# A change to a kernel

A Trainium2 kernel in Tile for eight cores. Each change is traced through the code before it is run; then its result is given, and at the end why.

## The inputs

From the reference program:

~~~python
kernel_name = 'mk_seq_postln_d1_jaxref_r4_5e6651'
_drawn_inputs = setup_float32
def setup_float32(seed: int=0):
    np.random.seed(seed)
    _w = jnp.asarray
    def _L0_attn_setup():
        import math
        import jax, jax.numpy as jnp
        import numpy as np
        B, S, DIM, HEADS = (1, 512, 256, 16)
        HEAD_DIM = DIM // HEADS
        key = jax.random.key(0)
        ks = jax.random.split(key, 6)
        scale = DIM ** (-0.5)
        x = jax.random.normal(ks[0], (B, S, DIM), jnp.float32)
        wq = jax.random.normal(ks[1], (DIM, DIM), jnp.float32) * scale
        wk = jax.random.normal(ks[2], (DIM, DIM), jnp.float32) * scale
        wv = jax.random.normal(ks[3], (DIM, DIM), jnp.float32) * scale
        wo = jax.random.normal(ks[4], (DIM, DIM), jnp.float32) * scale
        pope_bias = -jax.random.uniform(ks[5], (HEADS, HEAD_DIM), jnp.float32) * 3.0
        return {'x': x, 'wq': wq, 'wk': wk, 'wv': wv, 'wo': wo, 'pope_bias': pope_bias}
    _L0_attn_in = _L0_attn_setup()
    def _L0_ffn_setup():
        import math
        import jax, jax.numpy as jnp
        import numpy as np
        D_MODEL = 256
        D_HIDDEN = 1024
        N_EXPERTS = 8
        TOP_K = 2
        CAPACITY_FACTOR = 1.25
        key = jax.random.key(0)
        ks = jax.random.split(key, 8)
        s = 0.02
        x = jax.random.normal(ks[0], (4, 512, D_MODEL), dtype=jnp.float32)
        router_w = jax.random.normal(ks[1], (D_MODEL, N_EXPERTS), dtype=jnp.float32) * s
        router_b = jnp.zeros((N_EXPERTS,), dtype=jnp.float32)
        w1 = jax.random.normal(ks[2], (N_EXPERTS, D_MODEL, D_HIDDEN), dtype=jnp.float32) * s
        b1 = jnp.zeros((N_EXPERTS, D_HIDDEN), dtype=jnp.float32)
        w2 = jax.random.normal(ks[3], (N_EXPERTS, D_HIDDEN, D_MODEL), dtype=jnp.float32) * s
        b2 = jnp.zeros((N_EXPERTS, D_MODEL), dtype=jnp.float32)
        return {'x': x, 'router_w': router_w, 'router_b': router_b, 'w1': w1, 'b1': b1, 'w2': w2, 'b2': b2}
    _L0_ffn_in = _L0_ffn_setup()
    _d = {'L0_attn_x': _L0_attn_in['x'], 'L0_attn_wq': _L0_attn_in['wq'], 'L0_attn_wk': _L0_attn_in['wk'], 'L0_attn_wv': _L0_attn_in['wv'], 'L0_attn_wo': _L0_attn_in['wo'], 'L0_attn_pope_bias': _L0_attn_in['pope_bias'], 'L0_ffn_router_w': _L0_ffn_in['router_w'], 'L0_ffn_router_b': _L0_ffn_in['router_b'], 'L0_ffn_w1': _L0_ffn_in['w1'], 'L0_ffn_b1': _L0_ffn_in['b1'], 'L0_ffn_w2': _L0_ffn_in['w2'], 'L0_ffn_b2': _L0_ffn_in['b2']}
    _x0 = _d['L0_attn_x']
    _d['L0_attn_x'] = jax.random.normal(jax.random.fold_in(jax.random.key(0), 1), (4, 1024, 256), dtype=_x0.dtype)
    del _x0
    return _d
def setup_float32(seed=0):
    import zlib
    import numpy as np
    out = dict(_drawn_inputs(seed))
    spreads = {'L0_ffn_router_b': (0.0, 0.473), 'L0_ffn_b1': (0.0, 0.8), 'L0_ffn_b2': (0.0, 0.4)}
    factors = {}
    for name, (base, spread) in spreads.items():
        noise = np.random.default_rng([zlib.crc32(name.encode()), seed]).standard_normal(out[name].shape)
        drawn = base * np.exp(spread * noise) if base else spread * noise
        out[name] = jnp.asarray(drawn.astype(out[name].dtype))
    for name, factor in factors.items():
        out[name] = (out[name] * factor).astype(out[name].dtype)
    return out
def setup_inputs():
    return {k: jnp.asarray(v).astype(jnp.bfloat16) for k, v in setup_float32(0).items()}
~~~

## The kernel

This version passes the check below. Lines that stand in the diff are not repeated here, as marked.

~~~python
import math
import ml_dtypes
import numpy as np
import concourse.bass as bass
from concourse import mybir
# ... lines 6 to 11 stand in the diff
ENG = mybir.EngineType
S = 1024
NOWN = 512
NCH = 4
CS = 128
EPS = 1e-5
CAP = 640.0
def input_shard_spec():
    return {"L0_attn_x": (("core_a", "core_b"), None, None)}
def _tables():
    d = np.arange(16, dtype=np.float32)
    inv = np.float32(10000.0) ** (-(d / np.float32(16)))
    ang = (np.arange(S, dtype=np.float32)[:, None] * inv[None, :].astype(np.float32)).astype(np.float32)
    c = np.cos(ang.astype(np.float64)).T
    s = np.sin(ang.astype(np.float64)).T
    kt = np.concatenate([c, s], 0)
    t2 = np.concatenate([s, -c], 0)
    return np.tile(kt, (4, 1)), np.tile(t2, (4, 1))
def kernel(tc, ins, outs):
    nc = tc.nc
    bf = ml_dtypes.bfloat16
    x_in = ins["L0_attn_x"]
    out = outs[0]
    kt_np, t2_np = _tables()
    kt_d = nc.inline_tensor(kt_np.astype(bf), name="ktab")
    t2_d = nc.inline_tensor(t2_np.astype(bf), name="t2tab")
    cb = np.zeros((128, 128 * 3 + 128), np.float32)
    cb[:, 0:128] = np.eye(128)
    cb[:, 128:256] = np.triu(np.ones((128, 128)))
    cb[:, 256:384] = 1.0
    for p in range(128):
        h, cs, dd = p // 32, (p // 16) % 2, p % 16
        cb[h * 16 + dd, 384 + p] = 1.0
# ... lines 45 to 61 stand in the diff
    oth0 = nc.sync.snap(512 - half * 512)
    with (
        tc.sbuf_pool(name="const", bufs=1) as cp,
        tc.sbuf_pool(name="work", bufs=2) as wp,
        tc.sbuf_pool(name="pt", bufs=3) as pp,
        tc.psum_pool(name="ps", bufs=1) as ps,
    ):
        x_sb = cp.tile([128, 8, 256], BF, name="x_sb")
# ... lines 70 to 83 stand in the diff
        def tok(ap):
            return ap.rearrange("(t p) c -> p t c", p=128)
        nc.scalar.dma_start(out=cbt[:], in_=cb_d[:, :])
        nc.gpsimd.dma_start(out=pb64[:], in_=ins["L0_attn_pope_bias"][:, :].rearrange("(g h) d -> (h d) g", g=4))
        for i, n in ((1, "wk"), (0, "wq")):
            nc.scalar.dma_start(out=w_sb[:, i], in_=ins["L0_attn_" + n][:, :].rearrange("(t p) c -> p t c", p=128))
        nc.sync.dma_start(out=x_sb[:, 0:4], in_=tok(x_in[0, bass.ds(own0, 512), :]))
        nc.sync.dma_start(out=x_sb[:, 4:8], in_=tok(x_in[0, bass.ds(oth0, 512), :]))
        nc.sync.dma_start(out=t2t[:], in_=t2_d[:, bass.ds(own0, 512)])
# ... lines 93 to 106 stand in the diff
            nc.sync.dma_start(out=w2s[:, e], in_=ins["L0_ffn_w2"][e].rearrange("(j p) d -> p j d", p=128))
        ident = cbt[:, 0:128]
        tri = cbt[:, 128:256]
        ones_b = cbt[:, 256:384]
        iota8 = cft[:, 0:8]
        ones_f = cft[:, 72:200]
        V_sb = [cp.tile([128, 2, 16, 17], BF, name="V_sb%d" % i) for i in range(4)]
        for v in V_sb:
            nc.gpsimd.memset(v[:, :, :, 16:17], 1.0)
        zrow = cp.tile([128, 272], BF, name="zrow")
        nc.gpsimd.memset(zrow[:], 0.0)
        neghalf = cp.tile([128, 1], F32, name="neghalf")
# ... lines 119 to 135 stand in the diff
            return t
        def stile():
            t = ps.tile([128, 2, 512], F32, tag="s", bufs=2, name="s")
# ... lines 139 to 145 stand in the diff
            nc.vector.tensor_scalar(th[:], pbp[:, 0:4], -2.0 * math.pi, 0.0, ALU.max, ALU.min)
            nc.vector.tensor_scalar(th[:], th[:], math.pi, None, ALU.add)
            nc.vector.tensor_scalar(th[:], th[:], math.pi, -math.pi, ALU.min, ALU.max)
            sn = cp.tile([128, 4], F32, name="sn")
            sh = cp.tile([128, 4], F32, name="sh")
            nc.scalar.activation(sn[:], th[:], ACTF.Sin)
# ... lines 152 to 176 stand in the diff
                tp = mtile(BF)
                for cc in range(2):
                    for t in range(4):
                        tr(tp[:, cc * 512 + t * 128 : cc * 512 + t * 128 + 128], x_sb[:, hf * 4 + t, cc * 128 : cc * 128 + 128], ident)
                nc.vector.tensor_copy(xT[hf][:, 0], tp[:, 0:512])
                nc.scalar.copy(xT[hf][:, 1], tp[:, 512:1024])
# ... lines 183 to 202 stand in the diff
                    for cc in range(2):
                        o = cc * 256 + oc * 128
                        tr(tp[:, o : o + 128], w_sb[:, 2 + w, oc, cc * 128 : cc * 128 + 128], ident)
                nc.vector.tensor_copy(dst[:].rearrange("p a b -> p (a b)"), tp[:, 0:512])
            def vproj(t2):
                vp = mtile()
                for k in range(2):
                    t = t2 * 2 + k
                    hf, tt = t // 4, t % 4
                    for cc in range(2):
                        mm(vp[:, k * 256 : k * 256 + 256], lhsT=xT[hf][:, cc, tt * 128 : tt * 128 + 128], rhs=wvT[:, cc], start=(cc == 0), stop=(cc == 1))
                nc.vector.tensor_copy(
# ... lines 215 to 236 stand in the diff
                mv = wp.tile([128, 2], F32, name="mv")
                nc.vector.bn_aggr(mv[:], st[:])
                ve = wp.tile([128, 1], F32, name="ve")
                nc.vector.tensor_scalar(ve[:], mv[:, 1:2], EPS, None, ALU.add)
                rs = wp.tile([128, 1], F32, name="rs")
                nc.gpsimd.tensor_tensor(rs[:], ve[:], neghalf[:], ALU.pow)
                nc.vector.tensor_scalar(dst, src, mv[:, 0:1], rs[:], ALU.subtract, ALU.mult)
            ops = {}
            st_t = {}
            fillers = []
            def qk(i):
                c, g, t0 = sets[i]
                sp = stile()
                st_t[i] = sp
                for r in range(2):
                    t = t0 * 2 + r
                    mm(sp[:, r], lhsT=ke[g][:, t * 128 : t * 128 + 128], rhs=qez[g][:, c].rearrange("p h s -> p (h s)"), start=True, stop=True)
            def pv(i, pt):
                c, g, t0 = sets[i]
                if c not in ops:
                    ops[c] = ps.tile([128, 16, 17], F32, tag="o", bufs=1, name="op")
                    mm(ops[c][:].rearrange("p a b -> p (a b)"), lhsT=zrow[:, 0:128], rhs=zrow[:], start=True, stop=False, skip_group_check=True)
                op = ops[c]
                for r in range(2):
                    for h in range(4):
                        mm(
                            op[:, g * 4 + h, :],
                            lhsT=pt[:, r, h * 128 : h * 128 + 128],
                            rhs=V_sb[t0][:, r, g * 4 + h, :],
                            start=False,
                            stop=(g == 3 and t0 == 3 and r == 1 and h == 3),
                            skip_group_check=True,
                        )
            def attn_step(i):
                if i == 0:
                    qk(0)
                pt = pp.tile([128, 2, 512], BF, name="pt")
                nc.scalar.activation(pt[:].rearrange("p a b -> p (a b)"), st_t[i][:].rearrange("p a b -> p (a b)"), ACTF.Exp, scale=0.25)
                if i + 1 < len(sets):
                    qk(i + 1)
                pv_i = (i, pt)
                return pv_i
            def finish(c, op):
                rc = wp.tile([128, 16], F32, name="rc")
                nc.vector.reciprocal(rc[:], op[:, :, 16])
                on = wp.tile([128, 16, 16], BF, name="on")
                nc.vector.tensor_tensor(on[:], op[:, :, 0:16], rc[:].unsqueeze(2).broadcast_to([128, 16, 16]), ALU.mult)
                yield
                tp = mtile(BF)
                onf = on[:].rearrange("p a b -> p (a b)")
                for cc in range(2):
                    tr(tp[:, cc * 128 : cc * 128 + 128], onf[:, cc * 128 : cc * 128 + 128], ident)
                oT = wp.tile([128, 2, 128], BF, name="oT")
                nc.vector.tensor_copy(oT[:].rearrange("p a b -> p (a b)"), tp[:, 0:256])
                yield
                ap_ = mtile()
                for cc in range(2):
                    mm(ap_[:, 0:256], lhsT=oT[:, cc], rhs=woT[:, cc], start=(cc == 0), stop=(cc == 1))
# ... lines 295 to 312 stand in the diff
                i8 = wp.tile([128, 8], U32, name="i8")
                nc.vector.max(m8[:], lg[:])
                nc.vector.max_index(i8[:], m8[:], lg[:])
                i8f = wp.tile([128, 8], F32, name="i8f")
                nc.vector.tensor_copy(i8f[:], i8[:])
# ... lines 318 to 420 stand in the diff
            nc.vector.tensor_reduce(base[:], bs[:].rearrange("p a b -> p b a"), AX.X, ALU.add)
# ... lines 422 to 439 stand in the diff
                inc = cc_.remote_dma_broadcast_einops(yall[:], yb[:].rearrange("p a b -> p (a b)"), remote_sem=cc_.sems[0], repeat="R p f -> S p R f")
                cc_.wait_inc(cc_.sems[0], inc, acquire=[yall[:]])
            for r in range(8):
                b, hf = r // 2, r % 2
                eng = nc.sync if r % 2 == 0 else nc.scalar
                eng.dma_start(out=out[b, hf * 512 : hf * 512 + 512, :].rearrange("(c p) d -> p c d", p=128), in_=yall[:, r].rearrange("p (c d) -> p c d", c=NCH))
~~~

## The check

Each version is built for the chip and then run in the instruction-level simulator with its race detector on. The run must end, and the outputs must be finite and agree with the reference within bounds. A version can fail by a data race, a semaphore race, a deadlock, NaN or inf, wrong values, a read of memory that it has not written, or a refusal by the build. The simulator fills memory that was never written with NaN and refuses most reads of bytes that still belong to an earlier tile. Tile gives a tile its slot at its first write; tiles of one tag take their slots in the order in which the code first writes them, while other ready work may be reordered; a deadlock over slots is found when the kernel is built. The race detector takes semaphore waits and drains, with what follows from them, as order. Queue order serves between TensorE's matmuls and transposes, except in the row-tile case below; on another engine it does not order a compute instruction's write after an earlier compute instruction's read, whatever the distance. It also counts as data races, when nothing orders them, two engines on one PSUM bank and 32-partition quadrant, reads included; two matmuls from different row tiles of one tiling mode into one bank and quadrant; and two Pool instructions in which different Q7 cores both read or both write the same 16 partitions, the cores being counted from each operand's start partition. A wait on an engine's compute instruction covers its earlier compute instructions. Most reads of SBUF or PSUM bytes last written under another tensor's name are refused, padding included.

## Change 1, to the kernel above

~~~diff
--- before.py
+++ after.py
@@ -6,6 +6,7 @@
 F32 = mybir.dt.float32
 BF = mybir.dt.bfloat16
 U32 = mybir.dt.uint32
+I32 = mybir.dt.int32
 ACTF = mybir.ActivationFunctionType
 ALU = mybir.AluOpType
 AX = mybir.AxisListType
@@ -45,17 +46,17 @@
     cb_d = nc.inline_tensor(cb.astype(bf), name="cbf")
     cf = np.zeros((128, 8 + 64 + 128), np.float32)
     cf[:, 0:8] = np.arange(8)
-    cf[:, 8] = 0
     cf[:, 72:200] = 1.0
+    it_d = nc.inline_tensor(np.tile(np.arange(1, 257, dtype=np.float32), (128, 1)).astype(bf), name="iota256")
     cf_d = nc.inline_tensor(cf, name="cf32")
     pm = np.zeros((8, 128, 8), np.float32)
     for r in range(8):
         pm[r, :, :r] = 1.0
     pm_d = nc.inline_tensor(pm, name="pmask")
-    sel = np.zeros((128, 8, 128), np.float32)
+    sel = np.zeros((128, 8, 256), np.float32)
     for e in range(8):
         sel[e, e, :] = 1.0
-    sel_d = nc.inline_tensor(sel.reshape(128, 1024).astype(bf), name="selrow")
+    sel_d = nc.inline_tensor(sel.reshape(128, 2048).astype(bf), name="selrow")
     pid = nc.sync.partition_id()
     half = nc.sync.snap(pid % 2)
     own0 = nc.sync.snap(half * 512)
@@ -70,14 +71,15 @@
         cbt = cp.tile([128, 512], BF, name="cbt")
         cft = cp.tile([128, 200], F32, name="cft")
         pmt = cp.tile([128, 8], F32, name="pmt")
-        selt = cp.tile([128, 8, 128], BF, name="selt")
+        selt = cp.tile([128, 8, 256], BF, name="selt")
+        iot = cp.tile([128, 256], BF, name="iot")
         w_sb = cp.tile([128, 4, 2, 256], BF, name="w_sb")
         ktab = cp.tile([128, 1024], BF, name="ktab_s")
         t2t = cp.tile([128, 512], BF, name="t2_s")
         pb64 = cp.tile([64, 4], BF, name="pb64")
         rw = cp.tile([128, 2, 8], BF, name="rw")
         rb = cp.tile([1, 8], BF, name="rb")
-        b1n = cp.tile([64, 128], BF, name="b1n")
+        b1p = cp.tile([128, 1024], BF, name="b1p")
         b2p = cp.tile([128, 256], BF, name="b2p")
         w1s = cp.tile([128, 8, 2, 1024], BF, name="w1s")
         w2s = cp.tile([128, 8, 8, 256], BF, name="w2s")
@@ -93,14 +95,16 @@
         nc.sync.dma_start(out=ktab[:, 0:512], in_=kt_d[:, bass.ds(own0, 512)])
         nc.sync.dma_start(out=ktab[:, 512:1024], in_=kt_d[:, bass.ds(oth0, 512)])
         for i, n in ((2, "wv"), (3, "wo")):
-            nc.scalar.dma_start(out=w_sb[:, i], in_=ins["L0_attn_" + n][:, :].rearrange("(t p) c -> p t c", p=128))
+            nc.gpsimd.dma_start(out=w_sb[:, i], in_=ins["L0_attn_" + n][:, :].rearrange("(t p) c -> p t c", p=128))
         nc.sync.dma_start(out=rw[:], in_=ins["L0_ffn_router_w"][:, :].rearrange("(t p) e -> p t e", p=128))
         nc.sync.dma_start(out=rb[:], in_=ins["L0_ffn_router_b"][:].unsqueeze(0))
         nc.sync.dma_start(out=cft[:], in_=cf_d[:, :])
         nc.sync.dma_start(out=pmt[:], in_=pm_d[bass.ds(pid, 1), :, :].rearrange("a p e -> (a p) e"))
         nc.sync.dma_start(out=selt[:], in_=sel_d[:, :].rearrange("p (e t) -> p e t", e=8))
-        nc.sync.dma_start(out=b1n[:], in_=ins["L0_ffn_b1"][:, :].rearrange("e (j p) -> (e j) p", p=128))
-        nc.gpsimd.memset(b2p[:], 0.0)
+        nc.sync.dma_start(out=iot[:], in_=it_d[:, :])
+        nc.vector.memset(b1p[:], 0.0)
+        nc.vector.memset(b2p[:], 0.0)
+        nc.sync.dma_start(out=b1p[0:8, :], in_=ins["L0_ffn_b1"][:, :])
         nc.sync.dma_start(out=b2p[0:8, :], in_=ins["L0_ffn_b2"][:, :])
         for e in range(8):
             nc.sync.dma_start(out=w1s[:, e], in_=ins["L0_ffn_w1"][e].rearrange("(t p) h -> p t h", p=128))
@@ -119,17 +123,18 @@
         nc.gpsimd.memset(neghalf[:], -0.5)
         econst = cp.tile([128, 8], F32, name="econst")
         nc.gpsimd.memset(econst[:], math.e)
-        wqd = cp.tile([128, 2, 16, 2, 16], BF, name="wqd")
-        wkd = cp.tile([128, 2, 16, 2, 16], BF, name="wkd")
+        wd2 = cp.tile([128, 2, 2, 16, 2, 16], BF, name="wd2")
+        wqd, wkd = wd2[:, 0], wd2[:, 1]
         wvT = cp.tile([128, 2, 256], BF, name="wvT")
         woT = cp.tile([128, 2, 256], BF, name="woT")
-        xT = [cp.tile([128, 2, 512], BF, name="xT%d" % i) for i in range(2)]
-        qtab = [cp.tile([128, 512], BF, name="qtab%d" % g) for g in range(4)]
+        xTa = cp.tile([128, 2, 2, 512], BF, name="xTa")
+        xT = [xTa[:, i] for i in range(2)]
+        qta = cp.tile([128, 4, 512], BF, name="qta")
+        qtab = [qta[:, g] for g in range(4)]
         qez = [cp.tile([128, NCH, 4, 128], BF, name="qez%d" % g) for g in range(4)]
         for g in range(4):
-            nc.gpsimd.memset(qez[g][:], 0.0)
+            nc.vector.memset(qez[g][:], 0.0)
         ke = [cp.tile([128, 1024], BF, name="ke%d" % g) for g in range(4)]
-        b1T = cp.tile([128, 64], F32, name="b1T")
         def mtile(dt=F32):
             n = 512 if dt == F32 else 1024
             t = ps.tile([128, n], dt, tag="m", bufs=3, name="m")
@@ -139,7 +144,7 @@
             return t
         mm = nc.tensor.matmul
         tr = nc.tensor.transpose
-        with tc.manual_schedule(engines={ENG.PE, ENG.Activation}):
+        with tc.manual_schedule(engines={ENG.PE, ENG.Activation, ENG.DVE}):
             pbp = mtile()
             mm(pbp[:, 0:4], lhsT=cbt[0:64, 384:512], rhs=pb64[:], start=True, stop=True)
             th = cp.tile([128, 4], F32, name="th")
@@ -152,25 +157,21 @@
             nc.scalar.activation(sh[:], th[:], ACTF.Sin, scale=0.5)
             sinb = cp.tile([128, 4], F32, name="sinb")
             cosb = cp.tile([128, 4], F32, name="cosb")
-            nc.vector.tensor_scalar(sinb[:], sn[:], -1.0, None, ALU.mult)
-            nc.vector.tensor_tensor(cosb[:], sh[:], sh[:], ALU.mult)
-            nc.vector.tensor_scalar(cosb[:], cosb[:], 2.0, -1.0, ALU.mult, ALU.add)
-            for g in range(4):
-                eng = nc.vector if g == 0 else nc.gpsimd
-                qs = wp.tile([128, 512], BF, name="qs%d" % min(g, 1))
+            def qtabs(g):
+                eng = nc.vector if g in (0, 2) else nc.gpsimd
+                qs = wp.tile([128, 512], BF, name="qs%d" % (g % 2))
                 eng.tensor_scalar(qs[:], t2t[:], sinb[:, g : g + 1], None, ALU.mult)
-                if g == 0:
-                    eng.scalar_tensor_tensor(qtab[g][:], ktab[:, 0:512], cosb[:, g : g + 1], qs[:], ALU.mult, ALU.add)
-                else:
-                    eng.tensor_scalar(qtab[g][:], ktab[:, 0:512], cosb[:, g : g + 1], None, ALU.mult)
-                    eng.tensor_tensor(qtab[g][:], qtab[g][:], qs[:], ALU.add)
+                eng.tensor_scalar(qtab[g], ktab[:, 0:512], cosb[:, g : g + 1], None, ALU.mult)
+                eng.tensor_tensor(qtab[g], qtab[g], qs[:], ALU.add)
+            dmy = cp.tile([128, 1], F32, name="dmy")
+            nc.scalar.activation(dmy[:], neghalf[:], ACTF.Softplus)
             for w, dst in ((1, wkd), (0, wqd)):
                 tp = mtile(BF)
                 for oc in range(2):
                     for cc in range(2):
                         tr(tp[:, cc * 256 + oc * 128 : cc * 256 + oc * 128 + 128], w_sb[:, w, oc, cc * 128 : cc * 128 + 128], ident)
                 src = tp[:, 0:512].rearrange("p (a b) -> p a b", b=16)
-                d2 = dst[:].rearrange("p a b c d -> p (a b) c d")
+                d2 = dst.rearrange("p a b c d -> p (a b) c d")
                 nc.vector.tensor_copy(d2[:, :, 0, :], src)
                 nc.scalar.copy(d2[:, :, 1, :], src)
             for hf in range(2):
@@ -183,20 +184,29 @@
             def proj(dst, wd, g, hf):
                 for cc in range(2):
                     mm(dst, lhsT=wd[:, cc, g * 4 : g * 4 + 4].rearrange("p a b c -> p (a b c)"), rhs=xT[hf][:, cc], start=(cc == 0), stop=(cc == 1))
-            def qkgroup(g):
+            nc.vector.tensor_scalar(sinb[:], sn[:], -1.0, None, ALU.mult)
+            nc.vector.tensor_tensor(cosb[:], sh[:], sh[:], ALU.mult)
+            nc.vector.tensor_scalar(cosb[:], cosb[:], 2.0, -1.0, ALU.mult, ALU.add)
+            for g in range(4):
+                qtabs(g)
+            km, qm = {}, {}
+            def kproj(g):
                 kp = stile()
                 proj(kp[:, 0], wkd, g, 0)
                 proj(kp[:, 1], wkd, g, 1)
-                km = wp.tile([128, 1024], BF, name="km")
-                nc.scalar.activation(km[:], kp[:].rearrange("p a b -> p (a b)"), ACTF.Softplus)
-                nc.vector.tensor_tensor(ke[g][:], km[:], ktab[:], ALU.mult)
+                km[g] = wp.tile([128, 1024], BF, tag="km", bufs=3, name="km")
+                nc.scalar.activation(km[g][:], kp[:].rearrange("p a b -> p (a b)"), ACTF.Softplus)
+            def qproj(g):
                 qp = mtile()
                 proj(qp[:], wqd, g, 0)
-                qm = wp.tile([128, 512], BF, name="qm")
-                nc.scalar.activation(qm[:], qp[:], ACTF.Softplus)
+                qm[g] = wp.tile([128, 512], BF, tag="qm", bufs=4, name="qm")
+                nc.scalar.activation(qm[g][:], qp[:], ACTF.Softplus)
+            def kmul(g):
+                nc.vector.tensor_tensor(ke[g][:], km[g][:], ktab[:], ALU.mult)
+            def qmul(g):
                 for h in range(4):
                     r = slice(h * 32, h * 32 + 32)
-                    nc.vector.tensor_tensor(qez[g][r, :, h, :], qm[r, :].rearrange("p (c s) -> p c s", c=NCH), qtab[g][r, :].rearrange("p (c s) -> p c s", c=NCH), ALU.mult)
+                    nc.vector.tensor_tensor(qez[g][r, :, h, :], qm[g][r, :].rearrange("p (c s) -> p c s", c=NCH), qtab[g][r, :].rearrange("p (c s) -> p c s", c=NCH), ALU.mult)
             def wvo(w, dst):
                 tp = mtile(BF)
                 for oc in range(2):
@@ -215,22 +225,39 @@
                     V_sb[t2][:, :, :, 0:16].rearrange("p a h d -> p (a h) d"),
                     vp[:].rearrange("p (ah d) -> p ah d", d=16),
                 )
-            def b1prep():
-                tp = mtile(BF)
-                tr(tp[:, 0:64], b1n[:], ident[0:64, 0:64])
-                nc.vector.tensor_copy(b1T[:], tp[:, 0:64])
-            qkgroup(0)
-            wvo(0, wvT)
-            qkgroup(1)
-            qkgroup(2)
-            qkgroup(3)
+            for g in range(4):
+                kproj(g)
+                qproj(g)
+                if g == 0:
+                    wvo(0, wvT)
+                    kmul(0)
+                    qmul(0)
+                else:
+                    kmul(g)
+                if g == 1:
+                    vproj(0)
             x1 = cp.tile([128, NCH, 256], F32, name="x1")
-            x1T = cp.tile([128, NCH, 2, 128], BF, name="x1T")
-            acc = [cp.tile([128, NCH, 256], F32, name="acc%d" % k) for k in range(2)]
+            x1b = [cp.tile([128, 256], BF, name="x1b%d" % c) for c in range(NCH)]
             ohs = [cp.tile([128, NCH, 8], F32, name="oh%d" % k) for k in range(2)]
-            goh = [cp.tile([128, NCH, 8], F32, name="goh%d" % k) for k in range(2)]
+            gk = cp.tile([128, NCH, 2], F32, name="gk")
             maskb = cp.tile([128, NCH, 8], BF, name="maskb")
             posl = cp.tile([128, NCH, 8], F32, name="posl")
+            posp = [cp.tile([128, 8], F32, name="posp%d" % c) for c in range(NCH)]
+            cntp = [cp.tile([128, 8], F32, name="cntp%d" % p) for p in range(2)]
+            offs = [cp.tile([128, 8], F32, name="offs%d" % p) for p in range(2)]
+            nreg = [cp.tile([1, 16], I32, name="nreg%d" % p) for p in range(2)]
+            sel = [cp.tile([128, 8, 256], BF, name="sel%d" % t) for t in range(2)]
+            selk = [cp.tile([128, 2, 512], BF, name="selk%d" % t) for t in range(2)]
+            selT = cp.tile([128, 2, 2, 4, 128], BF, name="selT")
+            xs = [cp.tile([128, 2, 256], BF, name="xs%d" % i) for i in range(2)]
+            hb = [cp.tile([128, 8, 256], BF, name="hb%d" % e) for e in range(4)]
+            hb.append(w_sb[:].rearrange("p a b c -> p (a b c)").rearrange("p (j n) -> p j n", j=8))
+            hb.append(xTa[:].rearrange("p a b c -> p (a b c)").rearrange("p (j n) -> p j n", j=8))
+            hb.append(wd2[:].rearrange("p a b c d e -> p (a b c d e)").rearrange("p (j n) -> p j n", j=8))
+            hb.append(qta[:].rearrange("p a b -> p (a b)").rearrange("p (j n) -> p j n", j=8))
+            yT = cp.tile([128, 2, 768], BF, name="yT")
+            osl = cp.tile([128, 4, 256], BF, name="osl")
+            ysv = cp.tile([128, 2, 2, 256], BF, name="ysv")
             def layernorm(dst, src):
                 st = wp.tile([128, 6], F32, name="st")
                 nc.vector.bn_stats(st[:], src)
@@ -295,18 +322,18 @@
                 res = wp.tile([128, 256], F32, name="res")
                 nc.vector.tensor_tensor(res[:], ap_[:, 0:256], x_sb[:, c], ALU.add)
                 layernorm(x1[:, c], res[:])
-                x1b = wp.tile([128, 256], BF, name="x1b")
-                nc.vector.tensor_copy(x1b[:], x1[:, c])
+                nc.vector.tensor_copy(x1b[c][:], x1[:, c])
                 yield
                 tp = mtile(BF)
                 for cc in range(2):
-                    tr(tp[:, cc * 128 : cc * 128 + 128], x1b[:, cc * 128 : cc * 128 + 128], ident)
-                nc.vector.tensor_copy(x1T[:, c].rearrange("p a b -> p (a b)"), tp[:, 0:256])
+                    tr(tp[:, cc * 128 : cc * 128 + 128], x1b[c][:, cc * 128 : cc * 128 + 128], ident)
+                x1T = wp.tile([128, 2, 128], BF, name="x1T")
+                nc.vector.tensor_copy(x1T[:].rearrange("p a b -> p (a b)"), tp[:, 0:256])
                 yield
                 lp = mtile()
                 mm(lp[:, 0:8], lhsT=ones_b[0:1, :], rhs=rb[:], start=True, stop=False)
                 for cc in range(2):
-                    mm(lp[:, 0:8], lhsT=x1T[:, c, cc], rhs=rw[:, cc], start=False, stop=(cc == 1))
+                    mm(lp[:, 0:8], lhsT=x1T[:, cc], rhs=rw[:, cc], start=False, stop=(cc == 1))
                 lg = wp.tile([128, 8], F32, name="lg")
                 nc.vector.tensor_copy(lg[:], lp[:, 0:8])
                 m8 = wp.tile([128, 8], F32, name="m8")
@@ -318,103 +345,203 @@
                 for k in range(2):
                     nc.vector.tensor_scalar(ohs[k][:, c], iota8, i8f[:, k : k + 1], None, ALU.is_equal)
                 nc.vector.tensor_tensor(maskb[:, c], ohs[0][:, c], ohs[1][:, c], ALU.add)
+                yield
+                p, t = c // 2, c % 2
+                pq = mtile()
+                mm(pq[:, 0:8], lhsT=tri, rhs=maskb[:, c], start=True, stop=(t == 0))
+                if t == 1:
+                    mm(pq[:, 0:8], lhsT=ones_b, rhs=maskb[:, c - 1], start=False, stop=True)
+                    pc = mtile()
+                    mm(pc[:, 0:8], lhsT=ones_b, rhs=maskb[:, c - 1], start=True, stop=False)
+                    mm(pc[:, 0:8], lhsT=ones_b, rhs=maskb[:, c], start=False, stop=True)
+                nc.vector.tensor_copy(posp[c][:], pq[:, 0:8])
+                if t == 1:
+                    nc.vector.tensor_copy(cntp[p][:], pc[:, 0:8])
+                    nc.vector.tensor_scalar(nreg[p][:, 0:8], cntp[p][0:1, :], 1.0, None, ALU.max)
+                    nc.vector.memset(offs[p][:, 0:1], 0.0)
+                    for e in range(7):
+                        nc.vector.tensor_tensor(offs[p][:, e + 1 : e + 2], offs[p][:, e : e + 1], cntp[p][:, e : e + 1], ALU.add)
+                    nc.vector.tensor_copy(nreg[p][:, 8:16], offs[p][0:1, :])
+                posm = wp.tile([128, 8], F32, name="posm")
+                nc.vector.tensor_tensor(posm[:], posp[c][:], maskb[:, c], ALU.mult)
+                for e in range(8):
+                    nc.vector.tensor_scalar(sel[t][:, e], iot[:], posm[:, e : e + 1], None, ALU.is_equal)
+                yield
                 ls = wp.tile([128, 8], F32, name="ls")
-                nc.vector.tensor_scalar(ls[:], lg[:], m8[:, 0:1], None, ALU.subtract)
+                nc.vector.tensor_scalar(ls[:], m8[:], m8[:, 0:1], None, ALU.subtract)
                 ge = wp.tile([128, 8], F32, name="ge")
                 nc.gpsimd.tensor_tensor(ge[:], econst[:], ls[:], ALU.pow)
+                if p == 1:
+                    nc.vector.tensor_tensor(posl[:, c], posp[c][:], cntp[0][:], ALU.add)
+                else:
+                    nc.vector.tensor_copy(posl[:, c], posp[c][:])
+                if t == 1:
+                    for tt in range(2):
+                        cc = c - 1 + tt
+                        gsl = wp.tile([128, 8], F32, name="gsl")
+                        nc.vector.tensor_tensor(gsl[:], posp[cc][:], offs[p][:], ALU.add)
+                        for k in range(2):
+                            gm = wp.tile([128, 8], F32, name="gm")
+                            nc.vector.tensor_tensor(gm[:], gsl[:], ohs[k][:, cc], ALU.mult)
+                            gi = wp.tile([128, 2], F32, name="gi")
+                            nc.vector.tensor_reduce(gi[:, 0:1], gm[:], AX.X, ALU.add)
+                            nc.vector.tensor_scalar(gi[:, 1:2], gi[:, 0:1], -256.0, None, ALU.add)
+                            for q in range(2):
+                                nc.vector.tensor_scalar(selk[tt][:, k, q * 256 : q * 256 + 256], iot[:], gi[:, q : q + 1], None, ALU.is_equal)
                 gs = wp.tile([128, 1], F32, name="gs")
                 nc.vector.tensor_reduce(gs[:], ge[:], AX.X, ALU.add)
                 nc.vector.reciprocal(gs[:], gs[:])
+                nc.vector.tensor_scalar(gk[:, c], ge[:, 0:2], gs[:, 0:1], None, ALU.mult)
+            pe_sh, dv_sh, ac_sh, dv_off = {}, {}, {}, {}
+            def regs(p):
+                one, two, s256 = {}, {}, {}
+                for e in range(8):
+                    n = nc.tensor.value_load(nreg[p][0:1, e : e + 1], min_val=1, max_val=256)
+                    pe_sh[p, e] = nc.tensor.shape_register(p * 8 + e)
+                    nc.tensor.move_shape([pe_sh[p, e]], [[(1, n)]])
+                for e in range(8):
+                    n = nc.vector.value_load(nreg[p][0:1, e : e + 1], min_val=1, max_val=256)
+                    dv_sh[p, e] = nc.vector.shape_register(p * 8 + e)
+                    nc.vector.move_shape([dv_sh[p, e]], [[(1, n), (256, 2)]])
+            def aregs(p, rows):
+                for e in range(8):
+                    n = nc.scalar.value_load(nreg[p][0:1, e : e + 1], min_val=1, max_val=256)
+                    ac_sh[p, e] = nc.scalar.shape_register(p * 8 + e)
+                    nc.scalar.move_shape([ac_sh[p, e]], [[(1, n), (256, rows)]])
+            def compact(p, e):
+                sh = pe_sh[p, e]
+                xp = mtile()
+                x3 = xp[:].rearrange("p (a b) -> p a b", a=2)
+                for dh in range(2):
+                    for t in range(2):
+                        mm(x3[:, dh].shape_from_register(sh), lhsT=x1b[p * 2 + t][:, dh * 128 : dh * 128 + 128], rhs=sel[t][:, e].shape_from_register(sh), start=(t == 0), stop=(t == 1))
+                nc.vector.tensor_copy(xs[e % 2][:].shape_from_register(dv_sh[p, e]), x3.shape_from_register(dv_sh[p, e]))
+            def mm1_(p, e, j, o):
+                sh = pe_sh[p, e]
+                for cc in range(2):
+                    mm(o.shape_from_register(sh), lhsT=w1s[:, e, cc, j * 128 : j * 128 + 128], rhs=xs[e % 2][:, cc].shape_from_register(sh), start=(cc == 0), stop=False)
+                mm(o.shape_from_register(sh), lhsT=b1p[:, j * 128 : j * 128 + 128], rhs=selt[:, e].shape_from_register(sh), start=False, stop=True)
+            def mm1(p, e, jp):
+                hp = mtile()
+                h3 = hp[:].rearrange("p (a b) -> p a b", a=2)
+                for a in range(2):
+                    mm1_(p, e, jp * 2 + a, h3[:, a])
+                nc.vector.tensor_copy(hb[e][:, jp * 2 : jp * 2 + 2].shape_from_register(dv_sh[p, e]), h3.shape_from_register(dv_sh[p, e]))
+            def gelu0(p):
+                aregs(p, 8)
+                for e in range(8):
+                    nc.scalar.activation(hb[e][:, 0:8].shape_from_register(ac_sh[p, e]), hb[e][:, 0:8].shape_from_register(ac_sh[p, e]), ACTF.Gelu)
+            def mm1g(p, e, jq):
+                hp = stile()
+                h4 = hp[:].rearrange("p a (b n) -> p (a b) n", b=2)
+                for a in range(4):
+                    mm1_(p, e, jq * 4 + a, h4[:, a])
+                nc.scalar.activation(hb[e][:, jq * 4 : jq * 4 + 4].shape_from_register(ac_sh[p, e]), h4.shape_from_register(ac_sh[p, e]), ACTF.Gelu)
+            yps = {}
+            def mm2(p, e, dh):
+                sh = pe_sh[p, e]
+                if dh == 0:
+                    yps[e] = mtile()
+                y3 = yps[e][:].rearrange("p (a b) -> p a b", a=2)
+                for j in range(8):
+                    mm(y3[:, dh].shape_from_register(sh), lhsT=w2s[:, e, j, dh * 128 : dh * 128 + 128], rhs=hb[e][:, j].shape_from_register(sh), start=(j == 0), stop=False)
+                mm(y3[:, dh].shape_from_register(sh), lhsT=b2p[:, dh * 128 : dh * 128 + 128], rhs=selt[:, e].shape_from_register(sh), start=False, stop=True)
+                if dh == 1:
+                    off = nc.vector.value_load(nreg[p][0:1, 8 + e : 9 + e], min_val=0, max_val=512)
+                    nc.vector.tensor_copy(yT[:, :, bass.ds(off, 256)], y3)
+            def selTr(p, t):
+                tp = mtile(BF)
                 for k in range(2):
-                    nc.vector.scalar_tensor_tensor(goh[k][:, c], ge[:], gs[:, 0:1], ohs[k][:, c], ALU.mult, ALU.mult)
-                yield
-                pq = mtile()
-                mm(pq[:, 0:8], lhsT=tri, rhs=maskb[:, c], start=True, stop=(c == 0))
-                for c2 in range(c):
-                    mm(pq[:, 0:8], lhsT=ones_b, rhs=maskb[:, c2], start=False, stop=(c2 == c - 1))
-                nc.vector.tensor_copy(posl[:, c], pq[:, 0:8])
-            hbuf = {}
-            def mm1(c, e, hf):
-                if c not in hbuf:
-                    hbuf[c] = wp.tile([128, 8, 8, 128], BF, name="hb")
-                hb = hbuf[c]
-                mp = mtile()
-                for j in range(4):
-                    for cc in range(2):
-                        jj = hf * 4 + j
-                        mm(mp[:, j * 128 : j * 128 + 128], lhsT=w1s[:, e, cc, jj * 128 : jj * 128 + 128], rhs=x1T[:, c, cc], start=(cc == 0), stop=(cc == 1))
-                lo = e * 8 + hf * 4
-                nc.vector.tensor_tensor(
-                    hb[:, e, hf * 4 : hf * 4 + 4, :],
-                    mp[:].rearrange("p (j t) -> p j t", j=4),
-                    b1T[:, lo : lo + 4].unsqueeze(2).broadcast_to([128, 4, 128]),
-                    ALU.add,
-                )
-            def gelu(c):
-                hb = hbuf[c]
-                for q in range(4):
-                    v = hb[:, q * 2 : q * 2 + 2].rearrange("p a b c -> p (a b c)")
-                    nc.scalar.activation(v, v, ACTF.Gelu)
-            def mm2(c, e):
-                hb = hbuf[c]
-                mp = mtile()
-                mm(mp[:, 0:256], lhsT=selt[:, e], rhs=b2p[:], start=True, stop=False)
-                for j in range(8):
-                    mm(mp[:, 0:256], lhsT=hb[:, e, j], rhs=w2s[:, e, j], start=False, stop=(j == 7))
+                    for b in range(4):
+                        o = (k * 4 + b) * 128
+                        tr(tp[:, o : o + 128], selk[t][:, k, b * 128 : b * 128 + 128], ident)
+                nc.vector.tensor_copy(selT[:, t].rearrange("p a b c -> p (a b c)"), tp[:, :])
+            def ytr(p):
+                tp = mtile(BF)
+                for b in range(4):
+                    for dh in range(2):
+                        o = b * 256 + dh * 128
+                        tr(tp[:, o : o + 128], yT[:, dh, b * 128 : b * 128 + 128], ident)
+                nc.vector.tensor_copy(osl[:].rearrange("p a b -> p (a b)"), tp[:, :])
+            def uncomp(p, t):
+                yp = mtile()
                 for k in range(2):
-                    if e == 0:
-                        nc.vector.tensor_scalar(acc[k][:, c], mp[:, 0:256], goh[k][:, c, e : e + 1], None, ALU.mult)
-                    else:
-                        nc.vector.scalar_tensor_tensor(acc[k][:, c], mp[:, 0:256], goh[k][:, c, e : e + 1], acc[k][:, c], ALU.mult, ALU.add)
+                    for b in range(4):
+                        mm(yp[:, k * 256 : k * 256 + 256], lhsT=selT[:, t, k, b], rhs=osl[:, b], start=(b == 0), stop=(b == 3))
+                return yp
+            def uncomp_save(p, t):
+                yp = uncomp(p, t)
+                nc.vector.tensor_copy(ysv[:, t].rearrange("p a b -> p (a b)"), yp[:])
             sets = [(c, g, t0) for c in range(NCH) for g in range(4) for t0 in range(4)]
             fill = []
-            pre = [lambda t2=t2: vproj(t2) for t2 in range(4)]
-            misc = [lambda: wvo(1, woT), b1prep]
             gen = None
             for i in range(len(sets)):
                 c, k = i // 16, i % 16
                 pvi = attn_step(i)
-                if c == 0 and k < 4:
-                    pre[k]()
-                elif c == 0 and misc:
-                    misc.pop(0)()
-                if c > 0:
-                    left = 16 - k
+                if c == 0:
+                    if k in (0, 1, 2):
+                        vproj(k + 1)
+                    if k in (2, 5, 8):
+                        qmul(1 + (k - 2) // 3)
+                    if k == 10:
+                        wvo(1, woT)
+                if gen is not None and k >= 1:
+                    try:
+                        next(gen)
+                    except StopIteration:
+                        gen = None
+                        if c == 2:
+                            regs(0)
+                            fill += [lambda e=e: compact(0, e) for e in range(1)]
+                            for e in range(8):
+                                if e < 7:
+                                    fill.append(lambda e=e: compact(0, e + 1))
+                                fill += [lambda e=e, j=j: mm1(0, e, j) for j in range(4)]
+                                if e % 4 == 3:
+                                    fill.append(lambda e=e: selTr(0, e // 4))
+                if fill:
+                    left = len(sets) - i
                     for _ in range(-(-len(fill) // left)):
                         fill.pop(0)()
-                    if gen is not None and k % 1 == 0:
-                        try:
-                            next(gen)
-                        except StopIteration:
-                            gen = None
-                            fill += [lambda c=c, e=e, hf=hf: mm1(c - 1, e, hf) for e in range(8) for hf in range(2)]
                 pv(*pvi)
                 if k == 15:
                     gen = finish(c, ops[c])
                     next(gen)
-                    if c >= 1:
-                        gelu(c - 1)
-                        fill += [lambda c=c, e=e: mm2(c - 1, e) for e in range(8)]
+            gelu0(0)
+            fill = [lambda e=e, dh=dh: mm2(0, e, dh) for e in range(8) for dh in range(2)]
             for _ in gen:
-                pass
-            c = NCH - 1
-            fill += [lambda c=c, e=e, hf=hf: mm1(c, e, hf) for e in range(8) for hf in range(2)]
-            cnt_p = mtile()
-            for c in range(NCH):
-                mm(cnt_p[:, 0:8], lhsT=ones_b, rhs=maskb[:, c], start=(c == 0), stop=(c == NCH - 1))
+                for _ in range(3):
+                    if fill:
+                        fill.pop(0)()
             cnt = cp.tile([128, 8], F32, name="cnt")
-            nc.vector.tensor_copy(cnt[:], cnt_p[:, 0:8])
+            nc.vector.tensor_tensor(cnt[:], cntp[0][:], cntp[1][:], ALU.add)
             allc = cp.tile([1, 8, 8], F32, name="allc")
             with tc.collective(replica_groups=[list(range(8))], shared_outs=[allc[:]], sems=1) as cc_:
                 inc = cc_.remote_dma_broadcast_einops(allc[:], cnt[0:1, :], remote_sem=cc_.sems[0], repeat="R p f -> S p R f")
                 cc_.wait_inc(cc_.sems[0], inc, acquire=[allc[:]])
             while fill:
                 fill.pop(0)()
-            gelu(NCH - 1)
+            ytr(0)
+            for t in range(2):
+                uncomp_save(0, t)
+            regs(1)
+            aregs(1, 4)
+            for t in range(2):
+                selTr(1, t)
+            compact(1, 0)
+            for e in range(8):
+                for q in range(2):
+                    mm1g(1, e, q)
+                if e < 7:
+                    compact(1, e + 1)
+                if e >= 1:
+                    for dh in range(2):
+                        mm2(1, e - 1, dh)
+            for dh in range(2):
+                mm2(1, 7, dh)
+            ytr(1)
             bp = mtile()
             mm(bp[:, 0:64], lhsT=ones_f[0:1, :], rhs=allc[:].rearrange("p a b -> p (a b)"), start=True, stop=True)
-            for e in range(8):
-                mm2(NCH - 1, e)
             bs = cp.tile([128, 8, 8], F32, name="bs")
             nc.vector.tensor_tensor(bs[:], bp[:, 0:64].rearrange("p (a b) -> p a b", a=8), pmt[:].unsqueeze(2).broadcast_to([128, 8, 8]), ALU.mult)
             base = cp.tile([128, 8], F32, name="base")
@@ -422,18 +549,23 @@
             vm = cp.tile([128, NCH, 8], F32, name="vm")
             nc.vector.tensor_tensor(vm[:], posl[:], base[:].unsqueeze(1).broadcast_to([128, NCH, 8]), ALU.add)
             nc.vector.tensor_scalar(vm[:], vm[:], CAP, None, ALU.is_le)
-            vk = []
+            gv = cp.tile([128, NCH, 2], F32, name="gv")
             for k in range(2):
                 t = cp.tile([128, NCH, 8], F32, name="vt%d" % k)
                 nc.vector.tensor_tensor(t[:], vm[:], ohs[k][:], ALU.mult)
                 v = cp.tile([128, NCH], F32, name="vk%d" % k)
                 nc.vector.tensor_reduce(v[:], t[:], AX.X, ALU.add)
-                vk.append(v)
+                nc.vector.tensor_tensor(gv[:, :, k], v[:], gk[:, :, k], ALU.mult)
             yb = cp.tile([128, NCH, 256], BF, name="yb")
             for c in range(NCH):
+                if c < 2:
+                    y0, y1 = ysv[:, c, 0], ysv[:, c, 1]
+                else:
+                    yp = uncomp(1, c - 2)
+                    y0, y1 = yp[:, 0:256], yp[:, 256:512]
                 z = wp.tile([128, 256], F32, name="z")
-                nc.vector.scalar_tensor_tensor(z[:], acc[0][:, c], vk[0][:, c : c + 1], x1[:, c], ALU.mult, ALU.add)
-                nc.vector.scalar_tensor_tensor(z[:], acc[1][:, c], vk[1][:, c : c + 1], z[:], ALU.mult, ALU.add)
+                nc.vector.scalar_tensor_tensor(z[:], y0, gv[:, c, 0:1], x1[:, c], ALU.mult, ALU.add)
+                nc.vector.scalar_tensor_tensor(z[:], y1, gv[:, c, 1:2], z[:], ALU.mult, ALU.add)
                 layernorm(yb[:, c], z[:])
             yall = w1s[:, :, 0, :]
             with tc.collective(replica_groups=[list(range(8))], shared_outs=[yall[:]], sems=1) as cc_:
~~~

### Trace

**1. The hunks in order.**
- Constants: `I32`; `it_d` holds 1..256 in bf16; `sel_d` widens to 8×256.
- Tiles: `selt` [128,8,256], `iot`, `b1p` [128,1024]; `b1n` goes.
- Loads: wv and wo move to gpsimd; `b1p` and `b2p` are memset on VectorE, then rows 0:8 are loaded.
- `wd2`, `xTa` and `qta` become single tiles with views; `b1T` goes; the qez memsets move to VectorE.
- VectorE joins `manual_schedule`.
- The projections split into `kproj`, `qproj`, `kmul`, `qmul`; tags `km` (3) and `qm` (4).
- New `sel`, `selk`, `selT`, `xs`, `hb`, `yT`, `osl`, `ysv`, `nreg`.
- `finish` also builds positions, counts and selection matrices.
- The FFN runs on compacted tokens for two halves p, with shapes and offsets in registers.
- The tail uses `ysv`, `uncomp` and `gv`.

**2. Constants and exactness.** Are the iota values exact in bf16? 256 is a power of two and every integer below it fits in eight significant bits. Unpicked tokens have `posm` 0, which matches nothing in 1..256. For the second selection, offset plus position is at most 512, because 256 tokens pick two experts each, and `gi[:, 1:2]` subtracts 256 for the upper half.

**3. Early order.** `qk(i + 1)` at i=3 needs qez[1]. `if k in (2, 5, 8): qmul(1 + (k - 2) // 3)` issues that at i=2; groups 2 and 3 come at i=5 and 8, needed at i=7 and 11. V_sb[0] is written in the group loop at g=1, and V_sb[1..3] at k=0..2, each before its first `pv`. `wvo(1, woT)` at k=10 precedes `finish(0)`'s use of `woT`. `dmy` reads `neghalf`, memset earlier.

**4. Aliases.** Each of `w_sb`, `xTa`, `wd2` and `qta` holds 2048 bf16 per partition, as hb[4..7] need. Their last old readers (`wvo(1)`, `vproj(3)`, `qproj(3)`, `qmul(3)`) precede the first `mm1`, which comes only after `regs(0)` in chunk 2. The views keep the same tile's name, and the framework tracks the write after read.

**5. PSUM slots.** Could tag "m" with three slots lock? The most open at once in `finish` is `pq` and `pc`. One `yps[e]` can stay open between dh=0 and dh=1 while `finish` steps run, giving at most three. Each other tile is evacuated before its step yields. Nothing waits on itself. Banks: 3 + 2×2 + 1 = 8.

**6. Is `sel[t]` still chunk t's matrix when `compact(0, e)` reads it?** `sel` has two entries, t = c % 2, so chunk 2 overwrites chunk 0's. The timetable:
- `finish` has six yields. Its first `next` is at k=15, the others at k=1..5 of the next chunk, and it ends at k=6. `sel` is written in the k=5 step.
- `finish(1)` ends at i=38. The fill list has 1 + 7 + 32 + 2 = 42 items. With left = 26, two are popped per trip; 42−2m over 26−m stays above 1 while m < 16.
- `finish(2)` writes sel[0] at k=5 of chunk 3, i=53, before that trip's pops. By then 15×2 = 30 items have gone, indices 0..29.
- Item 0 is compact 0. Compact 1, 2, 3 and 4 stand at 1, 6, 11 and 16; selTr is at 21, compact 5 at 22, compact 6 at 27, and compact 7 at 32.

So `compact(0, 7)` is issued at i=54, after `nc.vector.tensor_scalar(sel[t][:, e], iot[:], posm[:, e : e + 1], None, ALU.is_equal)` ran with c=2. It multiplies `x1b[0]` by chunk 2's selection for expert 7. The tracked dependencies preserve this wrong program order. Expert 7's slots for chunk 0 receive the wrong tokens: finite wrong values. About a sixteenth of the tokens are touched; how far the outputs move against the bound is not shown.

**7. Same question for `selk` and `nreg`.** `selk` is rewritten only at t=1 of p=1, in the trailing `for _ in gen`. Both selTr(0, ·), items 21 and 41, are popped inside the loop. `nreg`, `offs` and `cntp` are indexed by p.

**8. Register-shaped tiles.** In `compact`, matmuls write n columns of each half and the copy takes [(1, n), (256, 2)], so it reads what was written. `mm1` copies the same n; `gelu0` and the second matmul read n columns of hb. `mm1g` uses four rows of n. The counts are clamped to at least 1 and cannot pass 256, the tokens of a half. For an empty expert `sel` is zero and `compact` gives one column of zeros.

**9. Does `mm2` keep the same discipline?** The writers are `mm(y3[:, dh].shape_from_register(sh), ...)` with `sh` = [(1, n)], so columns 0..n−1 of each 256-column half. The reader is `nc.vector.tensor_copy(yT[:, :, bass.ds(off, 256)], y3)`, with no shape register: it reads all 2×256 columns. With 512 picks over eight experts n averages 64, and at n=64 columns 64..255 of both halves are read without having been written in this tile.

Does anything initialise them? `mtile` is `t = ps.tile(...)` followed by `return t`; the hunk context ends at the tile line and the next printed line is the return. No memset stands there. The PSUM page says that a `first_mm` matmul clears bits, not data, and that bytes it does not write keep their old data. Those bytes were last written by an earlier "m" tile.

The intent is visible: expert e's tail in `yT` is overwritten by later experts, and offsets up to 512 plus 256 fit in 768. So the garbage never reaches `osl`. That protects the values, not the read. The check refuses most reads of bytes that belong to an earlier tile.

Could n be 256 for every expert? The eight counts sum to 512, so at most two could reach 256.

**10. The rest.** Matmul operands: lhsT `x1b` [tokens, 128 d] against `sel` [tokens, n] gives [d, n]. The bias terms use row e of `selt` and zero rows elsewhere. Two groups in one bank run one after the other, so the second start clears only finished bits. `ge` over sorted `m8` covers all eight logits, `gs` is its sum, and `ge[:, 0:2]` divided by that sum are the two gates. `yT` columns 0..511 are all written before `ytr`. VectorE reads one PSUM input per instruction in `z`. `osl` is rewritten by `ytr(1)` after `uncomp_save(0, ·)` has read it.

**11. Weighing.** Two faults stand. The full-width read in `mm2` occurs at mm2(0, 0, 1), on every schedule, for each expert with n < 256, and stops the run there. The stale `sel[0]` for expert 7 would show only in the final comparison. One doubt remains: whether all "m" tiles count as distinct owners of a slot; if not, the wrong values of step 6 decide. The forecast is a refused read of another tile's PSUM data.

Verdict before the run: it reads memory that it has not written, or goes out of bounds (chance of passing: 6 in 100).

### Result

The version read memory that it had not written, or went out of bounds.

~~~text
concourse.bass_interp.WorkerFailure: Worker process crashed during simulation: 1 (exit code 1), 2 (exit code 1), 3 (exit code 1), 4 (exit code 1), 5 (exit code 1), 6 (exit code 1), 7 (exit code 1), 8 (exit code 1)
Worker 1 raised RuntimeError: Attempt to read data for psum tensor m_2179 (id: 147) accessed memory that's potentially conflicting with
- m_1604 (line 140, id: 105)
- m_1872 (line 140, id: 132)
- m_1998 (line 140, 
~~~

## Trying a fix

Step 9 found the fault behind the message: the read of psum tensor m_2179 (id: 147) is likely `mm2`'s full-width copy of `y3`, and m_1604, m_1872 and m_1998, from line 140, are earlier "m" tiles. The printed list is cut. Step 6's stale `sel[0]` needs mending too.

~~~diff
--- before.py
+++ after.py
@@ -444,7 +444,8 @@
                     yps[e] = mtile()
                 y3 = yps[e][:].rearrange("p (a b) -> p a b", a=2)
+                mm(y3[:, dh], lhsT=zrow[:, 0:128], rhs=zrow[:, 0:256], start=True, stop=False)
                 for j in range(8):
-                    mm(y3[:, dh].shape_from_register(sh), lhsT=w2s[:, e, j, dh * 128 : dh * 128 + 128], rhs=hb[e][:, j].shape_from_register(sh), start=(j == 0), stop=False)
-                mm(y3[:, dh].shape_from_register(sh), lhsT=b2p[:, dh * 128 : dh * 128 + 128], rhs=selt[:, e].shape_from_register(sh), start=False, stop=True)
+                    mm(y3[:, dh].shape_from_register(sh), lhsT=w2s[:, e, j, dh * 128 : dh * 128 + 128], rhs=hb[e][:, j].shape_from_register(sh), start=False, stop=False)
+                mm(y3[:, dh], lhsT=b2p[:, dh * 128 : dh * 128 + 128], rhs=selt[:, e], start=False, stop=True)
                 if dh == 1:
                     off = nc.vector.value_load(nreg[p][0:1, 8 + e : 9 + e], min_val=0, max_val=512)
@@ -501,5 +502,5 @@
                                     fill.append(lambda e=e: selTr(0, e // 4))
                 if fill:
-                    left = len(sets) - i
+                    left = max(1, len(sets) - 11 - i)
                     for _ in range(-(-len(fill) // left)):
                         fill.pop(0)()
~~~

A zero matmul opens and the bias matmul closes all 256 columns of each half, so the copy reads only this tile's bytes; tails stay finite and later experts overwrite them. With left = 15 at i=38, three items go per trip and all 42 are gone by i=51, before i=53 rewrites `sel[0]`. No memory is added. The risks are the group check with register-shaped middle matmuls, and numerical or ordering faults that the crash hid. Chance of passing: 72 in 100.

The patched version passed the check.

The run confirms that the refused read is gone; the patched version was not run on a chip. The opening matmul gives the copied columns values, a cure. The count given before the run was one trip short: three items go per trip from i=38 to i=49 and two per trip from i=50 to i=52, so the 42 are gone by i=52. `compact(0, 7)`, index 32, goes at i=48, ahead of the rewrite at i=53; no run tested that hunk alone. It gives up filler for trips 53 to 63, and register-shaped bias matmuls. A copy of n columns per half, into `yT`, was another place.

## Why change 1 failed

The check's rule decides: most reads of bytes that still belong to an earlier tile are refused, here the copy's, even where the values are later overwritten. Before the change `mm2` used static shapes, so its 256 written columns were the 256 read.

For `sel[0]` the rule is that Tile keeps program order on a buffer: a read issued after a rewrite gets the new data. Before the change no FFN matmul read a selection matrix that a later chunk rewrote.

On a chip the full-width read alone would not change the outputs, by the code.

The trace in hindsight. The forecast before the first run was right, and step 9 decided it by setting n written columns against 256 read. Step 6's order recounts correctly: 30 items gone by i=53, compact 7 at index 32, issued at i=54. The patched version mends both faults at once, so no printed run shows whether the stale `sel[0]` alone would exceed the bounds; step 11's "if not, the wrong values of step 6 decide" stays unproven. The message settles step 11's doubt: the listed "m" tiles count as distinct owners.

To carry over. When matmuls take their column count from a register, compare it with the width of each PSUM reader of that tile; under this check a full-width copy needs a full-width write first, even where its tail is later overwritten.
